# Rescheduling the post-lookup pipeline of the DLRM tower across TensorE, ScalarE and VectorE, with tile 0 advanced, Gram work interleaved with layer 1, and the last tile's product split done in parts

A Trainium2 kernel in raw Bass, reviewed for correctness before it was run.

## The reference

~~~python
import numpy as np
import jax
import jax.numpy as jnp
def _softmax(x, axis=-1):
    return jax.nn.softmax(x, axis=axis)
def _gelu(x):
    return jax.nn.gelu(x, approximate=True)
def _silu(x):
    return jax.nn.silu(x)
def _sigmoid(x):
    return jax.nn.sigmoid(x)
def _layernorm(x, axis=-1, eps=1e-05):
    m = jnp.mean(x, axis=axis, keepdims=True)
    v = jnp.var(x, axis=axis, keepdims=True)
    return (x - m) / jnp.sqrt(v + eps)
def _scatter_add(tgt, idx, src, axis=0):
    return tgt.at[idx].add(src)
def _segment_sum(src, seg, n):
    return jax.ops.segment_sum(src, seg, n)
kernel_name = 'mk_dlrm_tower_d1_rec_r8_d074cc'
def setup_inputs(seed: int=0):
    np.random.seed(seed)
    _w = jnp.asarray
    def _rec_inputs():
        import jax
        import jax.numpy as jnp
        _tk = jax.random.key(seed)
        ids = jnp.stack([jax.random.randint(jax.random.fold_in(_tk, 200 + f), (512,), 0, v, jnp.int32) for f, v in enumerate([125000, 12500, 1250, 1000, 1000, 1000, 12500, 1000, 1000, 1250, 1000, 12500, 1250, 1250, 12500, 12500, 1250, 1250, 12500, 12500, 1000, 1250, 12500, 1250, 1000, 1000])], axis=1)
        tbl_0 = 0.05 * jax.random.normal(jax.random.fold_in(_tk, 500 + 0), (125000, 128), jnp.float32)
        tbl_1 = 0.05 * jax.random.normal(jax.random.fold_in(_tk, 500 + 1), (12500, 128), jnp.float32)
        tbl_2 = 0.05 * jax.random.normal(jax.random.fold_in(_tk, 500 + 2), (1250, 128), jnp.float32)
        tbl_3 = 0.05 * jax.random.normal(jax.random.fold_in(_tk, 500 + 3), (1000, 128), jnp.float32)
        tbl_4 = 0.05 * jax.random.normal(jax.random.fold_in(_tk, 500 + 4), (1000, 128), jnp.float32)
        tbl_5 = 0.05 * jax.random.normal(jax.random.fold_in(_tk, 500 + 5), (1000, 128), jnp.float32)
        tbl_6 = 0.05 * jax.random.normal(jax.random.fold_in(_tk, 500 + 6), (12500, 128), jnp.float32)
        tbl_7 = 0.05 * jax.random.normal(jax.random.fold_in(_tk, 500 + 7), (1000, 128), jnp.float32)
        tbl_8 = 0.05 * jax.random.normal(jax.random.fold_in(_tk, 500 + 8), (1000, 128), jnp.float32)
        tbl_9 = 0.05 * jax.random.normal(jax.random.fold_in(_tk, 500 + 9), (1250, 128), jnp.float32)
        tbl_10 = 0.05 * jax.random.normal(jax.random.fold_in(_tk, 500 + 10), (1000, 128), jnp.float32)
        tbl_11 = 0.05 * jax.random.normal(jax.random.fold_in(_tk, 500 + 11), (12500, 128), jnp.float32)
        tbl_12 = 0.05 * jax.random.normal(jax.random.fold_in(_tk, 500 + 12), (1250, 128), jnp.float32)
        tbl_13 = 0.05 * jax.random.normal(jax.random.fold_in(_tk, 500 + 13), (1250, 128), jnp.float32)
        tbl_14 = 0.05 * jax.random.normal(jax.random.fold_in(_tk, 500 + 14), (12500, 128), jnp.float32)
        tbl_15 = 0.05 * jax.random.normal(jax.random.fold_in(_tk, 500 + 15), (12500, 128), jnp.float32)
        tbl_16 = 0.05 * jax.random.normal(jax.random.fold_in(_tk, 500 + 16), (1250, 128), jnp.float32)
        tbl_17 = 0.05 * jax.random.normal(jax.random.fold_in(_tk, 500 + 17), (1250, 128), jnp.float32)
        tbl_18 = 0.05 * jax.random.normal(jax.random.fold_in(_tk, 500 + 18), (12500, 128), jnp.float32)
        tbl_19 = 0.05 * jax.random.normal(jax.random.fold_in(_tk, 500 + 19), (12500, 128), jnp.float32)
        tbl_20 = 0.05 * jax.random.normal(jax.random.fold_in(_tk, 500 + 20), (1000, 128), jnp.float32)
        tbl_21 = 0.05 * jax.random.normal(jax.random.fold_in(_tk, 500 + 21), (1250, 128), jnp.float32)
        tbl_22 = 0.05 * jax.random.normal(jax.random.fold_in(_tk, 500 + 22), (12500, 128), jnp.float32)
        tbl_23 = 0.05 * jax.random.normal(jax.random.fold_in(_tk, 500 + 23), (1250, 128), jnp.float32)
        tbl_24 = 0.05 * jax.random.normal(jax.random.fold_in(_tk, 500 + 24), (1000, 128), jnp.float32)
        tbl_25 = 0.05 * jax.random.normal(jax.random.fold_in(_tk, 500 + 25), (1000, 128), jnp.float32)
        _rk = jax.random.fold_in(_tk, 7)
        r_bottom_output = -0.000520686 + 1.00062 * jax.random.normal(jax.random.fold_in(_rk, 101), (512, 128), jnp.float32)
        W_top1 = 0.0456912 * jax.random.normal(jax.random.fold_in(_tk, 801), (479, 512), jnp.float32)
        W_top2 = 0.0441942 * jax.random.normal(jax.random.fold_in(_tk, 802), (512, 256), jnp.float32)
        W_top3 = 0.0625 * jax.random.normal(jax.random.fold_in(_tk, 803), (256, 1), jnp.float32)
        b_top1 = jnp.zeros((512,), jnp.float32)
        b_top2 = jnp.zeros((256,), jnp.float32)
        return (r_bottom_output, ids, tbl_0, tbl_1, tbl_2, tbl_3, tbl_4, tbl_5, tbl_6, tbl_7, tbl_8, tbl_9, tbl_10, tbl_11, tbl_12, tbl_13, tbl_14, tbl_15, tbl_16, tbl_17, tbl_18, tbl_19, tbl_20, tbl_21, tbl_22, tbl_23, tbl_24, tbl_25, W_top1, b_top1, W_top2, b_top2, W_top3)
    r_bottom_output, ids, tbl_0, tbl_1, tbl_2, tbl_3, tbl_4, tbl_5, tbl_6, tbl_7, tbl_8, tbl_9, tbl_10, tbl_11, tbl_12, tbl_13, tbl_14, tbl_15, tbl_16, tbl_17, tbl_18, tbl_19, tbl_20, tbl_21, tbl_22, tbl_23, tbl_24, tbl_25, W_top1, b_top1, W_top2, b_top2, W_top3 = _rec_inputs()
    def _L0_rec_setup():
        import jax, jax.numpy as jnp
        import numpy as np
        NUM_FEATURES = 27
        _TRIU_I, _TRIU_J = np.triu_indices(NUM_FEATURES, k=1)
        key = jax.random.key(seed)
        k1, k2 = jax.random.split(key)
        bottom_output = jax.random.normal(k1, (2048, 128), dtype=jnp.float32)
        embeddings = jax.random.normal(k2, (2048, 26, 128), dtype=jnp.float32)
        return {'bottom_output': bottom_output, 'embeddings': embeddings}
    _L0_rec_all = _L0_rec_setup()
    _L0_rec_in = {k: v for k, v in _L0_rec_all.items() if k in ()}
    del _L0_rec_all
    return {'r_bottom_output': r_bottom_output, 'ids': ids, 'tbl_0': tbl_0, 'tbl_1': tbl_1, 'tbl_2': tbl_2, 'tbl_3': tbl_3, 'tbl_4': tbl_4, 'tbl_5': tbl_5, 'tbl_6': tbl_6, 'tbl_7': tbl_7, 'tbl_8': tbl_8, 'tbl_9': tbl_9, 'tbl_10': tbl_10, 'tbl_11': tbl_11, 'tbl_12': tbl_12, 'tbl_13': tbl_13, 'tbl_14': tbl_14, 'tbl_15': tbl_15, 'tbl_16': tbl_16, 'tbl_17': tbl_17, 'tbl_18': tbl_18, 'tbl_19': tbl_19, 'tbl_20': tbl_20, 'tbl_21': tbl_21, 'tbl_22': tbl_22, 'tbl_23': tbl_23, 'tbl_24': tbl_24, 'tbl_25': tbl_25, 'W_top1': W_top1, 'b_top1': b_top1, 'W_top2': W_top2, 'b_top2': b_top2, 'W_top3': W_top3}
def reference(r_bottom_output, ids, tbl_0, tbl_1, tbl_2, tbl_3, tbl_4, tbl_5, tbl_6, tbl_7, tbl_8, tbl_9, tbl_10, tbl_11, tbl_12, tbl_13, tbl_14, tbl_15, tbl_16, tbl_17, tbl_18, tbl_19, tbl_20, tbl_21, tbl_22, tbl_23, tbl_24, tbl_25, W_top1, b_top1, W_top2, b_top2, W_top3):
    import jax
    import jax.numpy as jnp
    def _L0_rec_ref(bottom_output, embeddings):
        import jax, jax.numpy as jnp
        import numpy as np
        NUM_FEATURES = 27
        _TRIU_I, _TRIU_J = np.triu_indices(NUM_FEATURES, k=1)
        all_emb = jnp.concatenate([bottom_output[:, None, :], embeddings], axis=1)
        gram = jnp.einsum('bfd,bgd->bfg', all_emb, all_emb)
        return gram[:, _TRIU_I, _TRIU_J]
    e = jnp.stack([tbl_0[ids[:, 0]], tbl_1[ids[:, 1]], tbl_2[ids[:, 2]], tbl_3[ids[:, 3]], tbl_4[ids[:, 4]], tbl_5[ids[:, 5]], tbl_6[ids[:, 6]], tbl_7[ids[:, 7]], tbl_8[ids[:, 8]], tbl_9[ids[:, 9]], tbl_10[ids[:, 10]], tbl_11[ids[:, 11]], tbl_12[ids[:, 12]], tbl_13[ids[:, 13]], tbl_14[ids[:, 14]], tbl_15[ids[:, 15]], tbl_16[ids[:, 16]], tbl_17[ids[:, 17]], tbl_18[ids[:, 18]], tbl_19[ids[:, 19]], tbl_20[ids[:, 20]], tbl_21[ids[:, 21]], tbl_22[ids[:, 22]], tbl_23[ids[:, 23]], tbl_24[ids[:, 24]], tbl_25[ids[:, 25]]], axis=1)
    z = _L0_rec_ref(r_bottom_output, e)
    z = z.reshape(z.shape[0], -1)
    h = jnp.concatenate([z, r_bottom_output], axis=1)
    h = jnp.maximum(h @ W_top1 + b_top1, 0.0)
    h = jnp.maximum(h @ W_top2 + b_top2, 0.0)
    y = h @ W_top3
    return y
_drawn_inputs = setup_inputs
def setup_inputs(seed=0):
    import zlib
    import numpy as np
    out = dict(_drawn_inputs(seed))
    spreads = {'b_top1': (0.0, 0.1), 'b_top2': (0.0, 0.1)}
    factors = {}
    for name, (base, spread) in spreads.items():
        noise = np.random.default_rng([zlib.crc32(name.encode()), seed]).standard_normal(out[name].shape)
        drawn = base * np.exp(spread * noise) if base else spread * noise
        out[name] = jnp.asarray(drawn.astype(out[name].dtype))
    for name, factor in factors.items():
        out[name] = (out[name] * factor).astype(out[name].dtype)
    return out
~~~

## The kernel before

This version passed the check below.

~~~python
import concourse.bass as bass
from concourse import mybir
from contextlib import ExitStack
B = 512
D = 128
TABLES = 26
FEATURES = TABLES + 1
TILES = B // 128
LAST = TILES - 1
GROUPS = 32
BANK_GROUPS = GROUPS // 2
ROWS = COLS = FEATURES - 1
KTILES = 4
FIRST = FEATURES - 4 * KTILES
TURNS = [(range(FIRST + 4 * j, FIRST + 4 * j + 4), FIRST + 3 + 4 * j, j, 0) for j in range(4)] + [
    (range(7, 11), 10, 0, 14),
    (range(3, 7), 6, 1, 18),
    (range(1, 3), 2, 2, 22)]
SECOND_TURN = {j: n for n, (_, _, j, row) in enumerate(TURNS) if row}
BIAS_QUADRANT, BIAS_ROW = 3, 31
N1, N2 = 512, 256
K2 = N1 // 128
LOOKED_UP = [3, 4, 5, 7, 8, 10, 20, 24, 25]
LOOKED = len(LOOKED_UP)
VOCAB = 1000
VP = 125
VP_MAIN = VP // 16 * 16
VK = VOCAB // VP
FIRST_CHUNKS = 2
RING = 3
HOT_RING = 14
CHUNKS = KTILES + 1 + 2
CHUNK_RING = 2 * RING
SLOT_TABLE = [None] + LOOKED_UP + [f for f in range(TABLES) if f not in LOOKED_UP]
def dve_tiles(i):
    return VK - 1 - i % 2
def act_tiles_before(i):
    return i * VK - sum(dve_tiles(j) for j in range(i))
BANKS = [range(g, min(g + 4, FEATURES)) for g in range(LOOKED + 1, FEATURES, 4)]
def tower(nc, bottom, ids, hot_ids, tables, w1, w2, b2, w3, out):
    fp32, fp32r, i32 = mybir.dt.float32, mybir.dt.float32r, mybir.dt.int32
    ALU, ACT = mybir.AluOpType, mybir.ActivationFunctionType
    ctx = ExitStack()
    with ctx:
        def sb(name, shape, dt=fp32):
            return ctx.enter_context(nc.sbuf_tensor(name, shape, dt))
        def pb(name, shape):
            return ctx.enter_context(nc.psum_tensor(name, shape, fp32))
        def sem(name):
            return ctx.enter_context(nc.semaphore(name))
        idx = sb("idx", [128, TILES * TABLES], i32)
        hot = sb("hot", [128, RING, B], i32)
        row0 = sb("row0", [VP, 1], i32)
        row0f = sb("row0f", [VP, 1])
        minus_k = sb("minus_k", [VP, 2])
        tab = sb("tab", [128, RING, VK, D])
        tab_hi = sb("tab_hi", [VP, 2, VK, D], fp32r)
        tab_lo = sb("tab_lo", [VP, 2, VK, D], fp32r)
        square = sb("square", [VP, B])
        onehot = sb("onehot", [VP, HOT_RING, B], fp32r)
        bot = sb("bot", [128, TILES, D])
        emb = sb("emb", [128, 2, TABLES - LOOKED, D])
        embT_flat = sb("embT", [128, TILES * 128 * FEATURES + 8])
        embT = embT_flat[:, 0:TILES * 128 * FEATURES].rearrange("d (t p f) -> d t p f", p=128, f=FEATURES)
        bot_hi = sb("bot_hi", [128, TILES, 128], fp32r)
        bot_lo = sb("bot_lo", [128, TILES, 128], fp32r)
        sel = sb("sel", [128, len(TURNS), 4, 32])
        rows = sb("rows", [128, 2, COLS, GROUPS])
        prod_hi = sb("prod_hi", [128, KTILES, 128], fp32r)
        prod_lo = sb("prod_lo", [128, KTILES, 128], fp32r)
        w_hi = sb("w_hi", [128, CHUNKS, N1], fp32r)
        w_lo = sb("w_lo", [128, CHUNKS, N1], fp32r)
        b2s = sb("b2s", [1, N2])
        w3s = sb("w3s", [128, N2])
        b2_hi = sb("b2_hi", [1, N2], fp32r)
        b2_lo = sb("b2_lo", [1, N2], fp32r)
        ones = sb("ones", [128, 128])
        ones_r = sb("ones_r", [1, 128], fp32r)
        ident = sb("ident", [128, 128])
        h1 = sb("h1", [128, N1])
        h1T_hi = sb("h1T_hi", [128, K2, 128], fp32r)
        h1T_lo = sb("h1T_lo", [128, K2, 128], fp32r)
        h2w = sb("h2w", [128, N2])
        y = sb("y", [128, TILES])
        pT = [pb(f"pT{i}", [128, 512]) for i in range(2)]
        pG = [pb(f"pG{i}", [128, 2, 512]) for i in range(2)]
        pH1 = pb("pH1", [128, N1])
        pH2 = pb("pH2", [128, N2])
        s_ids = sem("s_ids")
        s_hotids = [sem(f"s_hotids{i}") for i in range(LOOKED)]
        s_tab = [sem(f"s_tab{i}") for i in range(LOOKED)]
        s_tab0_rest = sem("s_tab0_rest")
        s_bot = sem("s_bot")
        s_w = [sem(f"s_w{c}") for c in range(CHUNKS)]
        s_small = sem("s_small")
        s_b2 = sem("s_b2")
        s_ident0 = sem("s_ident0")
        s_ident = sem("s_ident")
        s_row0 = sem("s_row0")
        s_row0f = sem("s_row0f")
        s_rel = sem("s_rel")
        s_ones = sem("s_ones")
        s_pad = sem("s_pad")
        s_sel0 = sem("s_sel0")
        s_sel = sem("s_sel")
        s_prod1 = sem("s_prod1")
        s_row = [[sem(f"s_row{t}_{k}") for k in range(len(BANKS))] for t in range(TILES)]
        s_tabhi = sem("s_tabhi")
        s_tablo = sem("s_tablo")
        s_hotv = sem("s_hotv")
        s_sq = sem("s_sq")
        s_hota = sem("s_hota")
        s_look = sem("s_look")
        s_lookc = sem("s_lookc")
        s_bank = sem("s_bank")
        s_bankv = sem("s_bankv")
        s_banka = sem("s_banka")
        s_bothi = sem("s_bothi")
        s_botlo = sem("s_botlo")
        s_whi = sem("s_whi")
        s_wlo = sem("s_wlo")
        s_gram = sem("s_gram")
        s_rowsa = sem("s_rowsa")
        s_rowsv = sem("s_rowsv")
        s_turn = sem("s_turn")
        s_phi = sem("s_phi")
        s_plo = sem("s_plo")
        s_l1 = sem("s_l1")
        s_h1 = sem("s_h1")
        s_h1p = sem("s_h1p")
        s_h1hi = sem("s_h1hi")
        s_h1lo = sem("s_h1lo")
        s_l2 = sem("s_l2")
        s_y = sem("s_y")
        s_out = sem("s_out")
        block = ctx.enter_context(nc.Block())
        w1_hi, w1_lo = w_hi[:, 0:KTILES + 1, :], w_lo[:, 0:KTILES + 1, :]
        w2_hi, w2_lo = (w[:, KTILES + 1:, :].rearrange("p c (k n) -> p (c k) n", n=N2) for w in (w_hi, w_lo))
        def bank_slots(t, i):
            slots = BANKS[i]
            return embT[:, t, :, slots[0]:slots[-1] + 1].rearrange("d p f -> d f p")
        def bank(t, i):
            return pT[(t * len(BANKS) + i) % 2][:, 0:128 * len(BANKS[i])].rearrange(
                "d (f p) -> d f p", p=128)
        def hot_rows(i, k):
            return onehot[:, (i * VK + k) % HOT_RING, :]
        def wait_hot_free(engine, i, k):
            if i * VK + k >= HOT_RING:
                engine.wait_ge(s_look, i * VK + k - HOT_RING + 1)
        def chunk(c):
            table = (LOOKED + (c % CHUNK_RING) // 2) % RING
            return tab[:, table, VK // 2 * (c % 2):VK // 2 * (c % 2 + 1), :].rearrange("p k d -> p (k d)")
        def even(t, i):
            return (t * len(BANKS) + i) % 2 == 0
        def gram_blocks(t):
            return pG[t % 2][:, :, 0:BANK_GROUPS * COLS].rearrange("p b (i c) -> p b i c", c=COLS)
        def h1_turned(t, half):
            return pG[t % 2][:, half, 0:256].rearrange("p (k b) -> p k b", b=128)
        def products(t):
            return pG[t % 2][:, 0, :].rearrange("r (k p) -> r k p", p=128)
        def copy_rows(copy, t, half):
            return copy(rows[:, t % 2, :, BANK_GROUPS * half:BANK_GROUPS * (half + 1)],
                        gram_blocks(t)[:, half, :, :].rearrange("r i c -> r c i"))
        def h1_parts(t):
            if t < LAST:
                return [(pH1[:, :], slice(0, N1))]
            return [(pH1[:, 0:N1 // 2], slice(0, N1 // 2)), (pT[1][:, 0:N1 // 2], slice(N1 // 2, N1))]
        @block.sync
        def _(sp):
            def load_table(i, p0, p1, k0, k1, loaded):
                sp.dma_start(tab[p0:p1, i % RING, k0:k1, :], tables[LOOKED_UP[i]].rearrange(
                    "(p k) d -> p k d", k=VK)[p0:p1, k0:k1, :]).then_inc(loaded, 16)
            def load_lookup(i):
                if i >= RING:
                    sp.wait_ge(s_look, (i - RING + 1) * VK)
                sp.dma_start(hot[:, i % RING, :], hot_ids[i:i + 1, :].broadcast_to([128, B])).then_inc(s_hotids[i], 16)
                load_table(i, 0, VP_MAIN, 0, VK, s_tab[i])
                load_table(i, VP_MAIN, VP, 0, VK, s_tab[i])
            def load_weights(c):
                if c < CHUNK_RING:
                    sp.wait_ge(s_look, (LOOKED - RING + c // 2 + 1) * VK)
                else:
                    sp.wait_ge(s_wlo, c - CHUNK_RING + 1)
                if c <= KTILES:
                    dst, src = chunk(c), w1[:, c, :]
                else:
                    dst = chunk(c).rearrange("p (k n) -> p k n", n=N2)
                    src = w2.rearrange("(k p) n -> p k n", p=128)[:, 2 * (c - KTILES - 1):2 * (c - KTILES), :]
                sp.dma_start(dst, src).then_inc(s_w[c], 16)
            sp.dma_start(idx[:, :], ids.rearrange("(p t) f -> p (t f)", t=TILES)).then_inc(s_ids, 16)
            load_table(0, 0, VP_MAIN, 0, VK // 2, s_tab[0])
            load_table(0, VP_MAIN, VP, 0, VK, s_tab[0])
            load_table(0, 0, VP_MAIN, VK // 2, VK, s_tab0_rest)
            sp.dma_start(bot[:, :, :], bottom.rearrange("(p t) d -> p t d", t=TILES)).then_inc(s_bot, 16)
            load_lookup(1)
            load_lookup(2)
            sp.dma_start(b2s[:, :], b2.unsqueeze(0)).then_inc(s_small, 16)
            sp.dma_start(w3s[:, :], w3.rearrange("n o -> o n").broadcast_to([128, N2])).then_inc(s_small, 16)
            for i in range(RING, LOOKED):
                load_lookup(i)
            for c in range(CHUNKS):
                load_weights(c)
            sp.wait_ge(s_y, TILES)
            sp.dma_start(out.rearrange("(p t) o -> p (t o)", t=TILES), y[:, :]).then_inc(s_out, 16)
            sp.wait_ge(s_out, 16)
        @block.gpsimd
        def _(pool):
            nc.gpsimd.iota(row0[:, :], [[0, 1]], base=0, channel_multiplier=VK).then_inc(s_row0, 1)
            nc.gpsimd.memset(ident[:, :], 0.0).then_inc(s_ident0, 1)
            pool.wait_ge(s_ident0, 1)
            nc.gpsimd.affine_select(out=ident[:, :], in_=ident[:, :], compare_op=ALU.not_equal, fill=1.0,
                                    base=0, pattern=[[-1, 128]], channel_multiplier=1).then_inc(s_ident, 1)
            pool.wait_ge(s_ids, 16)
            for t in range(TILES):
                for i, slots in enumerate(BANKS):
                    if t >= 2:
                        pool.wait_ge(s_bank, 1 + (t - 2) * len(BANKS) + i + 1)
                    for g in slots:
                        f = SLOT_TABLE[g]
                        c = t * TABLES + f
                        nc.gpsimd.indirect_dma_start(
                            out=emb[:, t % 2, g - LOOKED - 1, :], out_offset=None, in_=tables[f],
                            in_offset=bass.IndirectOffsetOnAxis(ap=idx[:, c:c + 1], axis=0),
                        ).then_inc(s_row[t][i], 16)
        @block.vector
        def _(dve):
            def copy_bank(t, i):
                if even(t, i):
                    dve.wait_ge(s_bank, 1 + t * len(BANKS) + i + 1)
                    nc.vector.tensor_copy(bank_slots(t, i), bank(t, i)).then_inc(s_bankv, 1)
            def subtract(lo, whole, hi):
                return nc.vector.tensor_tensor(lo, whole, hi, ALU.subtract)
            def low_products(t):
                if t > 0:
                    dve.wait_ge(s_l1, t)
                else:
                    dve.wait_ge(s_prod1, 2)
                dve.wait_ge(s_phi, t + 1)
                subtract(prod_lo[0:127, :, :], products(t)[0:127, :, :], prod_hi[0:127, :, :]).then_inc(s_plo, 1)
            def second_rows(t):
                dve.wait_ge(s_gram, 2 * t + 2)
                if t >= 2:
                    dve.wait_ge(s_turn, t - 1)
                copy_rows(nc.vector.tensor_copy, t, 1).then_inc(s_rowsv, 1)
            def low_weights(c0, c1):
                for c in range(c0, c1):
                    dve.wait_ge(s_whi, c + 1)
                    subtract(w_lo[:, c, :], chunk(c), w_hi[:, c, :]).then_inc(s_wlo, 1)
            def low_h1(t):
                for half in range(2):
                    dve.wait_ge(s_h1hi, 2 * t + half + 1)
                    if t > 0:
                        dve.wait_ge(s_l2, t)
                    subtract(h1T_lo[:, 2 * half:2 * half + 2, :], h1_turned(t, half),
                             h1T_hi[:, 2 * half:2 * half + 2, :]).then_inc(s_h1lo, 1)
            def layer3(t):
                dve.wait_ge(s_l2, t + 1)
                if t > 0:
                    dve.wait_ge(s_y, t)
                nc.vector.scalar_tensor_tensor(out=h2w[:, :], in0=pH2[:, :], scalar=0.0, in1=w3s[:, :],
                                               op0=ALU.max, op1=ALU.mult, accum_out=y[:, t:t + 1]).then_inc(s_y, 1)
            for m in range(2):
                nc.vector.memset(minus_k[:, m:m + 1], -float(VK - 2 + m))
            nc.vector.memset(ones[:, :], 1.0).then_inc(s_ones, 1)
            nc.vector.memset(embT_flat[:, TILES * 128 * FEATURES:], 0.0).then_inc(s_pad, 1)
            nc.vector.memset(prod_lo[:, :, :].bitcast(fp32), 0.0).then_inc(s_prod1, 1)
            nc.vector.memset(sel[:, :, :, :], 0.0).then_inc(s_sel0, 1)
            dve.wait_ge(s_row0, 1)
            nc.vector.tensor_copy(row0f[:, :], row0[:, :]).then_inc(s_row0f, 1)
            dve.wait_ge(s_sel0, 1)
            dve.wait_ge(s_ident, 1)
            for n, (_, features, j, row) in enumerate(TURNS):
                nc.vector.tensor_copy(sel[:, n, :, row:row + features], ident[:, :].rearrange(
                    "r (s f) -> r s f", f=32)[:, :, 0:features]).then_inc(s_sel, 1)
            dve.wait_ge(s_row0f, 1)
            for i in range(LOOKED):
                dve.wait_ge(s_hotids[i], 16)
                nc.vector.tensor_scalar(hot[0:VP, i % RING, :], hot[0:VP, i % RING, :], row0f[:, :], None,
                                        ALU.subtract).then_inc(s_rel, 1)
                dve.wait_ge(s_rel, i + 1)
                for k in range(dve_tiles(i)):
                    wait_hot_free(dve, i, k)
                    nc.vector.tensor_scalar(hot_rows(i, k), hot[0:VP, i % RING, :], float(k), None,
                                            ALU.is_equal).then_inc(s_hotv, 1)
                dve.wait_ge(s_tabhi, i + 2)
                if i >= 2:
                    dve.wait_ge(s_look, (i - 1) * VK)
                subtract(tab_lo[:, i % 2, :, :], tab[0:VP, i % RING, :, :], tab_hi[:, i % 2, :, :]).then_inc(s_tablo, 1)
                if 2 <= i < 2 + len(BANKS):
                    copy_bank(0, i - 2)
            low_weights(0, FIRST_CHUNKS)
            for i in range(LOOKED - 2, len(BANKS)):
                copy_bank(0, i)
            dve.wait_ge(s_bothi, 1)
            subtract(bot_lo[:, :, :], embT[:, :, :, 0], bot_hi[:, :, :]).then_inc(s_botlo, 1)
            dve.wait_ge(s_small, 32)
            nc.vector.tensor_copy(ones_r[:, :], ones[0:1, :]).then_inc(s_b2, 1)
            nc.vector.tensor_copy(b2_hi[:, :], b2s[:, :]).then_inc(s_b2, 1)
            dve.wait_ge(s_b2, 2)
            subtract(b2_lo[:, :], b2s[:, :], b2_hi[:, :]).then_inc(s_b2, 1)
            copy_bank(1, 0)
            copy_bank(1, 1)
            low_weights(2, 3)
            copy_bank(1, 2)
            copy_bank(1, 3)
            low_weights(3, 4)
            copy_bank(1, 4)
            low_weights(4, KTILES + 1)
            second_rows(0)
            low_products(0)
            second_rows(1)
            low_weights(KTILES + 1, CHUNKS)
            low_products(1)
            copy_bank(2, 0)
            low_h1(0)
            layer3(0)
            low_h1(1)
            copy_bank(2, 2)
            layer3(1)
            copy_bank(2, 4)
            second_rows(2)
            low_products(2)
            low_h1(2)
            layer3(2)
            copy_bank(3, 1)
            copy_bank(3, 3)
            second_rows(3)
            low_products(3)
            low_h1(3)
            layer3(3)
        @block.scalar
        def _(act):
            def copy_bank(t, i):
                if not even(t, i):
                    act.wait_ge(s_bank, 1 + t * len(BANKS) + i + 1)
                    nc.scalar.copy(bank_slots(t, i), bank(t, i)).then_inc(s_banka, 1)
            def start_lookup(i):
                if i >= 2:
                    act.wait_ge(s_look, (i - 1) * VK)
                step = VK // 2 if i == 0 else VK
                for k in range(0, VK, step):
                    if k == 0:
                        act.wait_ge(s_tab[i], 32)
                    else:
                        act.wait_ge(s_tab0_rest, 16)
                    nc.scalar.copy(tab_hi[:, i % 2, k:k + step, :], tab[0:VP, i % RING, k:k + step, :]).then_inc(s_tabhi, 1)
                act.wait_ge(s_rel, i + 1)
                for k in range(dve_tiles(i), VK):
                    n = act_tiles_before(i) + k - dve_tiles(i)
                    if n > 0:
                        act.wait_ge(s_hota, n)
                    nc.scalar.activation(square[:, :], hot[0:VP, i % RING, :], ACT.Square,
                                         bias=minus_k[:, k - VK + 2:k - VK + 3]).then_inc(s_sq, 1)
                    act.wait_ge(s_sq, n + 1)
                    wait_hot_free(act, i, k)
                    nc.scalar.activation(hot_rows(i, k), square[:, :], ACT.Relu,
                                         bias=ones[0:VP, 0:1], scale=-1.0).then_inc(s_hota, 1)
            def high_weights(c0, c1):
                for c in range(c0, c1):
                    act.wait_ge(s_w[c], 16)
                    nc.scalar.copy(w_hi[:, c, :], chunk(c)).then_inc(s_whi, 1)
            def high_products(t):
                if t > 0:
                    act.wait_ge(s_l1, t)
                act.wait_ge(s_turn, t + 1)
                nc.scalar.copy(prod_hi[0:127, :, :], products(t)[0:127, :, :]).then_inc(s_phi, 1)
            def first_rows(t):
                act.wait_ge(s_gram, 2 * t + 1)
                if t >= 2:
                    act.wait_ge(s_turn, t - 1)
                copy_rows(nc.scalar.copy, t, 0).then_inc(s_rowsa, 1)
            def relu(t, halves=(0, 1)):
                for half in halves:
                    act.wait_ge(s_l1, t + 1 if t < LAST else t + 1 + half)
                    if t > 0:
                        act.wait_ge(s_h1p, 2 * (t - 1) + half + 1)
                    cols = slice(N1 // 2 * half, N1 // 2 * (half + 1))
                    psum = pH1[:, cols] if t < LAST else h1_parts(t)[half][0]
                    nc.scalar.activation(h1[:, cols], psum, ACT.Relu).then_inc(s_h1, 1)
            def high_h1(t, halves=(0, 1)):
                for half in halves:
                    act.wait_ge(s_h1p, 2 * t + half + 1)
                    if t > 0:
                        act.wait_ge(s_l2, t)
                    nc.scalar.copy(h1T_hi[:, 2 * half:2 * half + 2, :], h1_turned(t, half)).then_inc(s_h1hi, 1)
            act.dma_start(hot[:, 0, :], hot_ids[0:1, :].broadcast_to([128, B])).then_inc(s_hotids[0], 16)
            act.wait_ge(s_ones, 1)
            nc.scalar.copy(prod_hi[:, :, :], ones[:, :].unsqueeze(1).broadcast_to([128, KTILES, 128])).then_inc(s_prod1, 1)
            start_lookup(0)
            for i in range(LOOKED):
                if i + 1 < LOOKED:
                    start_lookup(i + 1)
                else:
                    high_weights(0, FIRST_CHUNKS)
                if i == 0:
                    act.wait_ge(s_bank, 1)
                    nc.scalar.copy(embT[:, :, :, 0], pT[1][:, :].rearrange("d (t p) -> d t p", p=128)).then_inc(s_banka, 1)
                act.wait_ge(s_look, (i + 1) * VK)
                nc.scalar.copy(embT[:, :, :, 1 + i], pG[i % 2][:, 0, :].rearrange(
                    "d (t p) -> d t p", p=128)).then_inc(s_lookc, 1)
                if 0 < i <= len(BANKS):
                    copy_bank(0, i - 1)
            act.wait_ge(s_banka, 1)
            nc.scalar.copy(bot_hi[:, :, :], embT[:, :, :, 0]).then_inc(s_bothi, 1)
            copy_bank(1, 0)
            copy_bank(1, 1)
            high_weights(2, 3)
            copy_bank(1, 2)
            copy_bank(1, 3)
            high_weights(3, 4)
            copy_bank(1, 4)
            high_weights(4, KTILES + 1)
            act.wait_ge(s_prod1, 2)
            first_rows(0)
            first_rows(1)
            high_products(0)
            high_weights(KTILES + 1, CHUNKS)
            relu(0)
            high_products(1)
            high_h1(0)
            relu(1)
            copy_bank(2, 1)
            high_h1(1)
            copy_bank(2, 3)
            first_rows(2)
            high_products(2)
            copy_bank(3, 0)
            relu(2)
            high_h1(2)
            copy_bank(3, 2)
            copy_bank(3, 4)
            first_rows(3)
            high_products(3)
            for half in range(2):
                relu(3, [half])
                high_h1(3, [half])
        @block.tensor
        def _(pe):
            def transpose_bank(t, i):
                slots = BANKS[i]
                pe.wait_ge(s_row[t][i], 16 * len(slots))
                n = (t * len(BANKS) + i) // 2
                if not even(t, i):
                    pe.wait_ge(s_banka, 1 + n)
                elif n > 0:
                    pe.wait_ge(s_bankv, n)
                for m, g in enumerate(slots):
                    last = nc.tensor.transpose(bank(t, i)[:, m, :], emb[:, t % 2, g - LOOKED - 1, :], ident[:, :])
                last.then_inc(s_bank, 1)
            def gram(t, half):
                if half == 0:
                    copied = (t + 1) * len(BANKS)
                    pe.wait_ge(s_bankv, (copied + 1) // 2)
                    pe.wait_ge(s_banka, 1 + copied // 2)
                for i in range(BANK_GROUPS):
                    for s in range(4):
                        p = GROUPS * s + half * BANK_GROUPS + i
                        first = (t * 128 + p) * FEATURES
                        last = nc.tensor.matmul(gram_blocks(t)[32 * s:32 * s + 32, half, i, :],
                                                embT_flat[:, first:first + 32], embT[:, t, p, 1:FEATURES],
                                                start=True, stop=True)
                last.then_inc(s_gram, 1)
            def turn(t):
                if t == 0:
                    pe.wait_ge(s_sel, len(TURNS))
                pe.wait_ge(s_rowsa, t + 1)
                pe.wait_ge(s_rowsv, t + 1)
                for s in range(4):
                    for n, (columns, _, j, row) in enumerate(TURNS):
                        c = columns[0] - 1
                        last = nc.tensor.matmul(products(t)[32 * j:32 * j + 32, 0:len(columns), 32 * s:32 * s + 32],
                                                sel[:, n, s, :], rows[:, t % 2, c:c + len(columns), :],
                                                start=row == 0, stop=SECOND_TURN.get(j, n) == n)
                last.then_inc(s_turn, 1)
            def high_terms(psum, a_hi, b_hi, b_lo, start, ready):
                for k in range(b_hi.shape[1]):
                    ready(k)
                    nc.tensor.matmul(psum, a_hi[:, k, :], b_hi[:, k, :], start=start and k == 0, stop=False)
                    nc.tensor.matmul(psum, a_hi[:, k, :], b_lo[:, k, :], start=False, stop=False)
            def low_terms(psum, a_lo, b_hi, stop, ready):
                K = b_hi.shape[1]
                for k in range(K):
                    ready(k)
                    last = nc.tensor.matmul(psum, a_lo[:, k, :], b_hi[:, k, :], start=False, stop=stop and k == K - 1)
                return last
            def layer1_bottom(t):
                if t == 0:
                    pe.wait_ge(s_wlo, KTILES + 1)
                    pe.wait_ge(s_bothi, 1)
                    pe.wait_ge(s_botlo, 1)
                else:
                    pe.wait_ge(s_h1, 2 * t)
                for psum, cols in h1_parts(t):
                    high_terms(psum, bot_hi[:, t:t + 1, :], w1_hi[:, KTILES:, cols], w1_lo[:, KTILES:, cols], True,
                               lambda k: None)
                    low_terms(psum, bot_lo[:, t:t + 1, :], w1_hi[:, KTILES:, cols], False, lambda k: None)
            def layer1_high(t, part):
                psum, cols = part
                high_terms(psum, prod_hi, w1_hi[:, 0:KTILES, cols], w1_lo[:, 0:KTILES, cols], False,
                           lambda k: pe.wait_ge(s_phi, t + 1))
            def layer1_low(t, part):
                psum, cols = part
                low_terms(psum, prod_lo, w1_hi[:, 0:KTILES, cols], True,
                          lambda k: pe.wait_ge(s_plo, t + 1)).then_inc(s_l1, 1)
            def layer1_products(t):
                for part in h1_parts(t):
                    layer1_high(t, part)
                    layer1_low(t, part)
            def transpose_h1(t, halves=(0, 1)):
                for half in halves:
                    pe.wait_ge(s_h1, 2 * t + half + 1)
                    for n in range(2):
                        col = 128 * (2 * half + n)
                        last = nc.tensor.transpose(h1_turned(t, half)[:, n, :], h1[:, col:col + 128], ident[:, :])
                    last.then_inc(s_h1p, 1)
            def layer2_high(t, half):
                if half == 0:
                    if t == 0:
                        pe.wait_ge(s_wlo, CHUNKS)
                        pe.wait_ge(s_b2, 3)
                    else:
                        pe.wait_ge(s_y, t)
                    nc.tensor.matmul(pH2[:, :], ones_r[:, :], b2_hi[:, :], start=True, stop=False)
                    nc.tensor.matmul(pH2[:, :], ones_r[:, :], b2_lo[:, :], start=False, stop=False)
                tiles = slice(2 * half, 2 * half + 2)
                high_terms(pH2[:, :], h1T_hi[:, tiles, :], w2_hi[:, tiles, :], w2_lo[:, tiles, :], False,
                           lambda k: pe.wait_ge(s_h1hi, 2 * t + half + 1))
            def layer2_low(t, half):
                tiles = slice(2 * half, 2 * half + 2)
                last = low_terms(pH2[:, :], h1T_lo[:, tiles, :], w2_hi[:, tiles, :], half == 1,
                                 lambda k: pe.wait_ge(s_h1lo, 2 * t + half + 1))
                if half == 1:
                    last.then_inc(s_l2, 1)
            def layer2(t):
                for half in range(2):
                    layer2_high(t, half)
                for half in range(2):
                    layer2_low(t, half)
            for i in range(LOOKED):
                if i >= 2:
                    pe.wait_ge(s_lookc, i - 1)
                for k in range(VK):
                    pe.wait_ge(s_tabhi, i + 1 if i == 0 and k < VK // 2 else i + 2)
                    if k < dve_tiles(i):
                        pe.wait_ge(s_hotv, i * VK - act_tiles_before(i) + k + 1)
                    else:
                        pe.wait_ge(s_hota, act_tiles_before(i) + k - dve_tiles(i) + 1)
                    nc.tensor.matmul(pG[i % 2][:, 0, :], tab_hi[:, i % 2, k, :], hot_rows(i, k),
                                     start=(k == 0), stop=False)
                pe.wait_ge(s_tablo, i + 1)
                for k in range(VK):
                    nc.tensor.matmul(pG[i % 2][:, 0, :], tab_lo[:, i % 2, k, :], hot_rows(i, k),
                                     start=False, stop=(k == VK - 1)).then_inc(s_look, 1)
                if i == 0:
                    pe.wait_ge(s_ident, 1)
                    pe.wait_ge(s_bot, 16)
                    for t in range(TILES):
                        last = nc.tensor.transpose(pT[1][:, 128 * t:128 * (t + 1)], bot[:, t, :], ident[:, :])
                    last.then_inc(s_bank, 1)
                elif i <= len(BANKS):
                    transpose_bank(0, i - 1)
            transpose_bank(1, 0)
            transpose_bank(1, 1)
            pe.wait_ge(s_lookc, LOOKED)
            pe.wait_ge(s_pad, 1)
            gram(0, 0)
            transpose_bank(1, 2)
            transpose_bank(1, 3)
            transpose_bank(1, 4)
            gram(0, 1)
            gram(1, 0)
            turn(0)
            gram(1, 1)
            layer1_bottom(0)
            layer1_products(0)
            turn(1)
            transpose_bank(2, 0)
            transpose_h1(0)
            layer1_bottom(1)
            layer1_products(1)
            transpose_bank(2, 1)
            layer2(0)
            transpose_h1(1)
            transpose_bank(2, 2)
            layer2(1)
            transpose_bank(2, 3)
            transpose_bank(2, 4)
            gram(2, 0)
            gram(2, 1)
            turn(2)
            transpose_bank(3, 0)
            layer1_bottom(2)
            layer1_products(2)
            transpose_h1(2)
            layer2(2)
            transpose_bank(3, 1)
            transpose_bank(3, 2)
            transpose_bank(3, 3)
            transpose_bank(3, 4)
            gram(3, 0)
            gram(3, 1)
            layer1_bottom(3)
            turn(3)
            first, second = h1_parts(3)
            layer1_high(3, first)
            layer1_low(3, first)
            layer1_high(3, second)
            transpose_h1(3, [0])
            layer1_low(3, second)
            layer2_high(3, 0)
            transpose_h1(3, [1])
            layer2_low(3, 0)
            layer2_high(3, 1)
            layer2_low(3, 1)
def weight_rows():
    import numpy as np
    zero = FEATURES * (FEATURES - 1) // 2 + D + 1
    feature = [0] + [f + 1 for f in SLOT_TABLE[1:]]
    rows = np.full((4, 32, KTILES + 1), zero)
    place = {(f, g): (j, row + f, k) for columns, features, j, row in TURNS
             for k, g in enumerate(columns) for f in range(min(features, g))}
    for (f, g), at in place.items():
        a, b = sorted((feature[f], feature[g]))
        rows[at] = a * (2 * FEATURES - a - 1) // 2 + b - a - 1
    rows[BIAS_QUADRANT, BIAS_ROW, 0] = zero - 1
    rows = rows.reshape(128, KTILES + 1)
    rows[:, KTILES] = zero - 1 - D + np.arange(D)
    return rows
def kernel(**inputs):
    import numpy as np
    import concourse.bacc as bacc
    from concourse import mybir
    from concourse.bass_utils import run_bass_kernel_spmd as run
    nc = bacc.Bacc("TRN2", target_bir_lowering=False, num_devices=1)
    w1 = np.asarray(inputs["W_top1"])
    b1 = np.asarray(inputs["b_top1"])
    ids = np.asarray(inputs["ids"])
    arrays = {"bottom": inputs["r_bottom_output"], "ids": ids}
    arrays["hot_ids"] = ids.reshape(128, TILES, TABLES).transpose(2, 1, 0)[LOOKED_UP].reshape(LOOKED, B)
    arrays.update({f"tbl_{f}": inputs[f"tbl_{f}"] for f in range(TABLES)})
    arrays["w1"] = np.concatenate([w1, b1[None], np.zeros_like(b1[None])])[weight_rows()]
    arrays.update({"w2": inputs["W_top2"], "b2": inputs["b_top2"], "w3": inputs["W_top3"]})
    arrays = {name: np.ascontiguousarray(a) for name, a in arrays.items()}
    aps = {name: nc.dram_tensor(name, a.shape, mybir.dt.from_np(a.dtype), kind="ExternalInput").ap()
           for name, a in arrays.items()}
    out = nc.dram_tensor("out", (B, 1), mybir.dt.float32, kind="ExternalOutput").ap()
    tower(nc, aps["bottom"], aps["ids"], aps["hot_ids"], [aps[f"tbl_{f}"] for f in range(TABLES)],
          aps["w1"], aps["w2"], aps["b2"], aps["w3"], out)
    r = run(nc, [arrays], core_ids=[0])
    return r.results[0]["out"]
~~~

## The change

The change shortens the dependent chain after the table lookups. Tile 0's Gram, turn and layer 1 start earlier, and tile 1's Gram matmuls are cut into quarters that fill TensorE while ScalarE and VectorE prepare the high and low product halves. For the last tile, the high/low split of the products is done in two parts of two k-tiles each, so layer 1 can start on the first part while the second is still being split. The first loads also wait for the ids, so that the row gathers can begin as early as possible.

~~~diff
--- before.py
+++ after.py
@@ -187,8 +187,9 @@
                     dst = chunk(c).rearrange("p (k n) -> p k n", n=N2)
                     src = w2.rearrange("(k p) n -> p k n", p=128)[:, 2 * (c - KTILES - 1):2 * (c - KTILES), :]
                 sp.dma_start(dst, src).then_inc(s_w[c], 16)
             sp.dma_start(idx[:, :], ids.rearrange("(p t) f -> p (t f)", t=TILES)).then_inc(s_ids, 16)
+            sp.wait_ge(s_ids, 16)
             load_table(0, 0, VP_MAIN, 0, VK // 2, s_tab[0])
             load_table(0, VP_MAIN, VP, 0, VK, s_tab[0])
             load_table(0, 0, VP_MAIN, VK // 2, VK, s_tab0_rest)
             sp.dma_start(bot[:, :, :], bottom.rearrange("(p t) d -> p t d", t=TILES)).then_inc(s_bot, 16)
@@ -229,15 +230,16 @@
                     dve.wait_ge(s_bank, 1 + t * len(BANKS) + i + 1)
                     nc.vector.tensor_copy(bank_slots(t, i), bank(t, i)).then_inc(s_bankv, 1)
             def subtract(lo, whole, hi):
                 return nc.vector.tensor_tensor(lo, whole, hi, ALU.subtract)
-            def low_products(t):
+            def low_products(t, part=None):
+                ks = slice(0, KTILES) if part is None else slice(2 * part, 2 * part + 2)
                 if t > 0:
                     dve.wait_ge(s_l1, t)
                 else:
                     dve.wait_ge(s_prod1, 2)
-                dve.wait_ge(s_phi, t + 1)
-                subtract(prod_lo[0:127, :, :], products(t)[0:127, :, :], prod_hi[0:127, :, :]).then_inc(s_plo, 1)
+                dve.wait_ge(s_phi, t + 1 + (part or 0))
+                subtract(prod_lo[0:127, ks, :], products(t)[0:127, ks, :], prod_hi[0:127, ks, :]).then_inc(s_plo, 1)
             def second_rows(t):
                 dve.wait_ge(s_gram, 2 * t + 2)
                 if t >= 2:
                     dve.wait_ge(s_turn, t - 1)
@@ -300,33 +302,31 @@
             subtract(b2_lo[:, :], b2s[:, :], b2_hi[:, :]).then_inc(s_b2, 1)
             copy_bank(1, 0)
             copy_bank(1, 1)
             low_weights(2, 3)
-            copy_bank(1, 2)
+            second_rows(0)
             copy_bank(1, 3)
-            low_weights(3, 4)
-            copy_bank(1, 4)
-            low_weights(4, KTILES + 1)
-            second_rows(0)
+            low_weights(3, KTILES + 1)
             low_products(0)
+            low_weights(KTILES + 1, CHUNKS)
             second_rows(1)
-            low_weights(KTILES + 1, CHUNKS)
+            low_h1(0)
+            layer3(0)
             low_products(1)
             copy_bank(2, 0)
-            low_h1(0)
-            layer3(0)
+            copy_bank(2, 2)
             low_h1(1)
-            copy_bank(2, 2)
             layer3(1)
             copy_bank(2, 4)
             second_rows(2)
             low_products(2)
+            copy_bank(3, 1)
             low_h1(2)
             layer3(2)
-            copy_bank(3, 1)
             copy_bank(3, 3)
             second_rows(3)
-            low_products(3)
+            for part in range(2):
+                low_products(3, part)
             low_h1(3)
             layer3(3)
         @block.scalar
         def _(act):
@@ -358,13 +358,14 @@
             def high_weights(c0, c1):
                 for c in range(c0, c1):
                     act.wait_ge(s_w[c], 16)
                     nc.scalar.copy(w_hi[:, c, :], chunk(c)).then_inc(s_whi, 1)
-            def high_products(t):
+            def high_products(t, part=None):
+                ks = slice(0, KTILES) if part is None else slice(2 * part, 2 * part + 2)
                 if t > 0:
                     act.wait_ge(s_l1, t)
                 act.wait_ge(s_turn, t + 1)
-                nc.scalar.copy(prod_hi[0:127, :, :], products(t)[0:127, :, :]).then_inc(s_phi, 1)
+                nc.scalar.copy(prod_hi[0:127, ks, :], products(t)[0:127, ks, :]).then_inc(s_phi, 1)
             def first_rows(t):
                 act.wait_ge(s_gram, 2 * t + 1)
                 if t >= 2:
                     act.wait_ge(s_turn, t - 1)
@@ -382,8 +383,9 @@
                     act.wait_ge(s_h1p, 2 * t + half + 1)
                     if t > 0:
                         act.wait_ge(s_l2, t)
                     nc.scalar.copy(h1T_hi[:, 2 * half:2 * half + 2, :], h1_turned(t, half)).then_inc(s_h1hi, 1)
+            act.wait_ge(s_ids, 16)
             act.dma_start(hot[:, 0, :], hot_ids[0:1, :].broadcast_to([128, B])).then_inc(s_hotids[0], 16)
             act.wait_ge(s_ones, 1)
             nc.scalar.copy(prod_hi[:, :, :], ones[:, :].unsqueeze(1).broadcast_to([128, KTILES, 128])).then_inc(s_prod1, 1)
             start_lookup(0)
@@ -404,34 +406,33 @@
             nc.scalar.copy(bot_hi[:, :, :], embT[:, :, :, 0]).then_inc(s_bothi, 1)
             copy_bank(1, 0)
             copy_bank(1, 1)
             high_weights(2, 3)
+            first_rows(0)
             copy_bank(1, 2)
-            copy_bank(1, 3)
-            high_weights(3, 4)
+            high_weights(3, KTILES + 1)
+            act.wait_ge(s_prod1, 2)
+            high_products(0)
             copy_bank(1, 4)
-            high_weights(4, KTILES + 1)
-            act.wait_ge(s_prod1, 2)
-            first_rows(0)
+            high_weights(KTILES + 1, CHUNKS)
             first_rows(1)
-            high_products(0)
-            high_weights(KTILES + 1, CHUNKS)
             relu(0)
+            high_h1(0)
             high_products(1)
-            high_h1(0)
+            copy_bank(2, 1)
             relu(1)
-            copy_bank(2, 1)
+            copy_bank(2, 3)
             high_h1(1)
-            copy_bank(2, 3)
             first_rows(2)
+            copy_bank(3, 0)
             high_products(2)
-            copy_bank(3, 0)
             relu(2)
             high_h1(2)
             copy_bank(3, 2)
             copy_bank(3, 4)
             first_rows(3)
-            high_products(3)
+            for part in range(2):
+                high_products(3, part)
             for half in range(2):
                 relu(3, [half])
                 high_h1(3, [half])
         @block.tensor
@@ -446,21 +447,22 @@
                     pe.wait_ge(s_bankv, n)
                 for m, g in enumerate(slots):
                     last = nc.tensor.transpose(bank(t, i)[:, m, :], emb[:, t % 2, g - LOOKED - 1, :], ident[:, :])
                 last.then_inc(s_bank, 1)
-            def gram(t, half):
-                if half == 0:
+            def gram(t, half, quarters=(0, 1)):
+                if half == 0 and quarters[0] == 0:
                     copied = (t + 1) * len(BANKS)
                     pe.wait_ge(s_bankv, (copied + 1) // 2)
                     pe.wait_ge(s_banka, 1 + copied // 2)
-                for i in range(BANK_GROUPS):
+                for i in range(BANK_GROUPS // 2 * quarters[0], BANK_GROUPS // 2 * (quarters[-1] + 1)):
                     for s in range(4):
                         p = GROUPS * s + half * BANK_GROUPS + i
                         first = (t * 128 + p) * FEATURES
                         last = nc.tensor.matmul(gram_blocks(t)[32 * s:32 * s + 32, half, i, :],
                                                 embT_flat[:, first:first + 32], embT[:, t, p, 1:FEATURES],
                                                 start=True, stop=True)
-                last.then_inc(s_gram, 1)
+                if quarters[-1] == 1:
+                    last.then_inc(s_gram, 1)
             def turn(t):
                 if t == 0:
                     pe.wait_ge(s_sel, len(TURNS))
                 pe.wait_ge(s_rowsa, t + 1)
@@ -493,16 +495,18 @@
                 for psum, cols in h1_parts(t):
                     high_terms(psum, bot_hi[:, t:t + 1, :], w1_hi[:, KTILES:, cols], w1_lo[:, KTILES:, cols], True,
                                lambda k: None)
                     low_terms(psum, bot_lo[:, t:t + 1, :], w1_hi[:, KTILES:, cols], False, lambda k: None)
-            def layer1_high(t, part):
+            def parts_to(t, k):
+                return t + 1 if t < LAST else t + 1 + k // 2
+            def layer1_high(t, part, k0=0, k1=KTILES):
                 psum, cols = part
-                high_terms(psum, prod_hi, w1_hi[:, 0:KTILES, cols], w1_lo[:, 0:KTILES, cols], False,
-                           lambda k: pe.wait_ge(s_phi, t + 1))
+                high_terms(psum, prod_hi[:, k0:k1, :], w1_hi[:, k0:k1, cols], w1_lo[:, k0:k1, cols], False,
+                           lambda k: pe.wait_ge(s_phi, parts_to(t, k0 + k)))
             def layer1_low(t, part):
                 psum, cols = part
                 low_terms(psum, prod_lo, w1_hi[:, 0:KTILES, cols], True,
-                          lambda k: pe.wait_ge(s_plo, t + 1)).then_inc(s_l1, 1)
+                          lambda k: pe.wait_ge(s_plo, parts_to(t, k))).then_inc(s_l1, 1)
             def layer1_products(t):
                 for part in h1_parts(t):
                     layer1_high(t, part)
                     layer1_low(t, part)
@@ -563,38 +567,43 @@
             transpose_bank(1, 1)
             pe.wait_ge(s_lookc, LOOKED)
             pe.wait_ge(s_pad, 1)
             gram(0, 0)
+            gram(0, 1)
             transpose_bank(1, 2)
+            turn(0)
             transpose_bank(1, 3)
             transpose_bank(1, 4)
-            gram(0, 1)
-            gram(1, 0)
-            turn(0)
-            gram(1, 1)
             layer1_bottom(0)
-            layer1_products(0)
+            whole, = h1_parts(0)
+            gram(1, 0, [0])
+            layer1_high(0, whole, 0, 2)
+            gram(1, 0, [1])
+            layer1_high(0, whole, 2, 4)
+            gram(1, 1, [0])
+            layer1_low(0, whole)
+            gram(1, 1, [1])
+            transpose_h1(0)
             turn(1)
+            layer2(0)
             transpose_bank(2, 0)
-            transpose_h1(0)
             layer1_bottom(1)
             layer1_products(1)
             transpose_bank(2, 1)
-            layer2(0)
+            transpose_bank(2, 2)
             transpose_h1(1)
-            transpose_bank(2, 2)
+            transpose_bank(2, 3)
             layer2(1)
-            transpose_bank(2, 3)
             transpose_bank(2, 4)
             gram(2, 0)
             gram(2, 1)
+            transpose_bank(3, 0)
             turn(2)
-            transpose_bank(3, 0)
             layer1_bottom(2)
             layer1_products(2)
+            transpose_bank(3, 1)
             transpose_h1(2)
             layer2(2)
-            transpose_bank(3, 1)
             transpose_bank(3, 2)
             transpose_bank(3, 3)
             transpose_bank(3, 4)
             gram(3, 0)
~~~

## The check

The check is the build for the chip, then a run in the instruction-level simulator with its race detector on. The run must end, and the outputs must be finite and agree with the reference within bounds. The ways it can end:

A. it passes
B. a data race: two accesses to the same memory (SBUF, PSUM or DRAM) that nothing orders, a PSUM bank conflict among them
C. a semaphore race: a wait that different increments can meet, or an increment or clear that is not ordered with a wait and can change what the wait sees
D. deadlock or hang: instructions wait on each other for ever, whether the build finds the cycle, the simulator stops, or the run times out
E. NaN or inf turns up in an output or on the way
F. wrong values: finite, but they differ from the reference by more than the check allows
G. a read of memory that was never written or still holds another tile's data, or an access out of bounds
H. the build refuses the kernel: no space, an operand or instruction that the hardware rules do not allow, or a check of the builder such as low-precision accumulation
I. the chip stops the program with an error

## The review, before the run

**Deadlock.** The four orders were walked together.
- `turn(0)` needs `first_rows(0)` and `second_rows(0)`. Both now precede anything that depends on the turn, and `gram(0, 1)` is issued before it.
- `gram(1, 0, [0])` waits for `s_bankv` 5 and `s_banka` 6. The sixth is ACT's `copy_bank(1, 4)`, behind `high_products(0)`, which needs only `s_turn` 1.
- `layer1_bottom(0)` needs `s_wlo` 5. DVE reaches it before `low_products(0)`, and ACT supplies `s_whi` 5 before its turn wait.
- `second_rows(1)` needs `s_gram` 4, which follows `layer1_low(0)`. That needs `s_plo` 1, earlier on DVE.
- `layer2(0)` needs `s_wlo` 7 and `s_h1lo` 2, both ahead of `layer3(0)`.
- Tiles 2 and 3: banks 12, 14, 16 and 18 find `s_bankv` 6, 7, 8 and 9. Banks 13, 15, 17 and 19 find `s_banka` 7, 8, 9 and 10. No cycle was found.

**Semaphore counts.** Only the second quarter increments `s_gram`, so it still rises by two per tile. `s_phi` and `s_plo` reach 3 after tile 2, then 4 and 5. `parts_to(3, k)` gives 4, 4, 5, 5. `s_l1` ends at 5, as `relu(3, [half])` expects. Each of these counters has one producing engine, in order. The new `s_ids` waits are plain.

**SBUF reuse.**
- `rows` has two slots and keeps the `s_turn` guard.
- `prod_hi` and `prod_lo` are rewritten only after `s_l1`. In tile 3 the parts written are disjoint from the parts TensorE reads.
- Row 127 keeps its initial ones and zeros; the `s_prod1` wait still precedes `high_products(0)`.
- The 32-wide Gram read past sample 127 touches slots 0–4 of the next tile, slot 0 written by ScalarE's copy of the bottom output and slots 1–4 by the lookups; for the last tile it touches the zeroed pad.

**PSUM reuse.**
- `transpose_h1(0)` overwrites `pG[0]` after `s_h1`, which follows `s_l1` and `s_plo`.
- `gram(2, *)` follows `s_h1lo` 2 through `layer2(0)`.
- `gram(1, *)` uses `pG[1]`, and the open layer 1 accumulation is in `pH1`, so no start flag clears another group's bits.
- `pT[1]` is reused for tile 3 after `s_banka` 11.

**Least trusted place: the split products of tile 3.** `products(t)` is `pG[t % 2][:, 0, :]`, 512 fp32 per partition, exactly one 2 KiB bank. Splitting it with `slice(2 * part, 2 * part + 2)` gives columns 0–255 and 256–511 of the same bank.

ACT finishes `high_products(3, 0)` and raises `s_phi` to 4. Its next instruction, `high_products(3, 1)`, waits only for `s_l1` 3 and `s_turn` 4, both already met, and reads columns 256–511 of `pG[1]` bank 0.

DVE's `low_products(3, 0)` is released by `s_phi` 4 and reads columns 0–255 of that bank on the same partitions 0–126. Nothing orders these two reads. Only `low_products(3, 1)`, which waits for 5, comes after ACT's second read.

The Trainium skill's "PSUM — Partial Sum Buffer" counts two engines on one bank and quadrant as a collision, read against read and disjoint columns included.

The previous version had no such pair. DVE waited for the whole ACT copy of the products. `h1_turned` halves and the two row halves lie in separate banks, and `pT[0]` and `pT[1]` are divided between DVE and ACT. If the detector applies the bank rule to reads, this pair is reported. If it demands a write, the kernel passes.

**Numerics and build.** The accumulation order within each `pH1` sum is unchanged, and the slices have legal shapes and partitions. No new unwritten read appears.

Chances: A 0.31, B 0.62, C 0.01, D 0.02, E 0.005, F 0.015, G 0.01, H 0.01, I 0.00.

Forecast: B

## The result

The version failed with a data race.

~~~text
PsumBankConflict: PSUM bank conflict (core 0): DVE READ(pG1) and the earlier Activation READ(pG1) both use PSUM bank 4, partitions 0-31, and nothing orders them: the earlier instruction is Activation instruction #87 and engine DVE is only synchronized with Activation instructions through #86. Two engines may not access one 2048-byte PSUM bank within the same 32-partition quadrant at the same time, reads included and whether or not their bytes overlap (here partitions 0-126 on Activation and 0-126 on DVE): the bank is one single-ported RAM per partition and the hardware does not arbitrate. On trn2 the NEFF runs to completion and NRT reports TRAINIUM_NC_ERROR_TYPE_PSUM_COLLISION (NRT_EXEC_COMPLETED_WITH_ERR, code 1004), a colliding read can return corrupted data and a colliding Activation or DVE write is mostly dropped; measured for every pairing of a PE write, an Activation read or write and a DVE read or write in one block, clean across quadrants and across banks. Order the two with a semaphore wait, or put them on different banks. (neuron-cc's scheduler fences such pairs, in a pass concourse does not run; Tile serializes the accesses to each PSUM bank.)
Prior Instruction I-823 : ACT TensorCopy wait:S[s_turn]>=4 out=[dt.float32r@prod_hi_set+256:[[512, 127], [1, 256]]] in=[dt.float32@pG1_set+256:[[1024, 127], [1, 256]]]  update:S[s_phi]++1
Current Instruction I-593 : DVE TensorTensor wait:S[s_phi]>=4 out=[dt.float32r@prod_lo_set:[[512, 127], [1, 256]]] in=[dt.float32@pG1_set:[[1024, 127], [1, 256]], dt.float32r@prod_hi_set:[[512, 127], [1, 256]]] op=AluOpType.subtract  update:S[s_plo]++1
~~~

## The repair

A later version passed the same check. Against the failing version:

~~~diff
--- before.py
+++ after.py
@@ -237,7 +237,7 @@
                     dve.wait_ge(s_l1, t)
                 else:
                     dve.wait_ge(s_prod1, 2)
-                dve.wait_ge(s_phi, t + 1 + (part or 0))
+                dve.wait_ge(s_phi, t + 1 if part is None else t + 2)
                 subtract(prod_lo[0:127, ks, :], products(t)[0:127, ks, :], prod_hi[0:127, ks, :]).then_inc(s_plo, 1)
             def second_rows(t):
                 dve.wait_ge(s_gram, 2 * t + 2)
~~~

## Why

**The fault.** The change splits tile 3's product split into two parts. On ScalarE the loop `for part in range(2):` calls `high_products(3, part)`, and each call copies `products(t)[0:127, ks, :]` and increments `s_phi`. On VectorE `low_products(3, part)` waits with `dve.wait_ge(s_phi, t + 1 + (part or 0))`, so part 0 waits for 4 and part 1 for 5.

**The counts.** `s_phi` gets one increment from each of tiles 0, 1 and 2, which makes 3. Tile 3's two copies raise it to 4 and then 5. Part 0 of the subtraction is therefore released as soon as part 0 of the copy is done.

At that moment ScalarE's next instruction is part 1 of the copy. Its waits, `act.wait_ge(s_l1, t)` and `act.wait_ge(s_turn, t + 1)`, were already met for part 0. So it runs with nothing between it and VectorE's part 0.

**The bank.** `products(t)` is `pG[t % 2][:, 0, :]`: 512 fp32 per partition, one 2 KiB bank of `pG[1]`. The two parts are columns 0–255 and 256–511 of that bank, on partitions 0–126 both times. They share no byte, but they share the bank and its quadrants.

**The message.** The two printed instructions are this pair.
- I-823 waits for `S[s_turn]>=4` and reads `pG1_set+256`: `high_products(3, 1)`.
- I-593 waits for `S[s_phi]>=4` and reads `pG1_set` from 0: `low_products(3, 0)`.

The message says that DVE is synchronized with Activation only through #86, while the read in question is #87. The wait for 4 covers the first copy and not the second. "partitions 0-31" is the quadrant reported; both reads span 0–126.

The version before the change waited for one copy of all four k-tiles, so ScalarE had no product read left when VectorE began.

**The repair.** One line changes: `dve.wait_ge(s_phi, t + 1 if part is None else t + 2)`. In tile 3 both parts now wait for 5, which comes only after ScalarE's second read has completed. The unsplit calls for tiles 0 to 2 keep `t + 1`.

ScalarE next touches this bank in `high_h1(3, [half])` with half 0. That needs `transpose_h1(3, [0])`, which needs `relu(3, [0])`. The relu waits for `s_l1` 4, raised by `layer1_low(3, first)`, which waits for `s_plo` 5 at its last two k-tiles. Both VectorE reads are therefore finished by then.

This cures the fault, because it adds a real order between the two engines. It gives up the overlap of VectorE's first subtraction with ScalarE's second copy. The rest of the split remains: `layer1_high(3, first)` can still start at `s_phi` 4, and `s_plo` still rises in two steps.

**What is not to blame.** The repaired version keeps the reordered streams, the Gram quarters, the `s_ids` waits and the SBUF slicing of `prod_hi` and `prod_lo`, and it passes. None of them caused the report.

**What is not settled.** No timing is shown, so it is unknown how far the two reads would overlap and what the split still gains after the repair. Putting the two parts in different banks might be another way out (not run).

## On a chip

Yes, if the two reads overlap in time: the Trainium skill's "PSUM — Partial Sum Buffer" reports measurements on trn2 in which a ScalarE read and a VectorE read of one bank and quadrant raised `PSUM_COLLISION` on 20 of 20 executes, disjoint columns included, and colliding readers mostly got wrong data. Here that could corrupt the products of tile 3 and so its outputs, with the run ending in status 1004. This kernel was not run on a chip, and whether these two short reads would overlap there is not shown.

## The review in hindsight

The review named the exact pair, `high_products(3, 1)` against `low_products(3, 0)`, and the forecast was right. The deciding step was to map `slice(2 * part, 2 * part + 2)` to columns 0–255 and 256–511 "of the same bank" and then to ask which ScalarE instruction the wait for 4 does not cover. Its release count of 4 for `low_products(3, 0)` is the one in the message.

One flaw is that it left the verdict on a condition: "If the detector applies the bank rule to reads, this pair is reported. If it demands a write, the kernel passes." The skill page it had just cited counts reads against reads, and the check's own list puts a PSUM bank conflict under B as an access pair that nothing orders. The 0.31 on a pass was more doubt than those two texts support.

## What to carry to other kernels

When one PSUM read is split into parts so that two engines can pipeline, check whether the parts still lie in one 2 KiB bank and the same 32-partition quadrants; disjoint columns do not keep two engines apart, and two reads conflict as well. For each weakened wait, list what the producing engine does next: a semaphore that covers part 0 says nothing about part 1. Ways to mend such a pair are to hold the second engine until the first has finished its reads, as the repair did, or to place the parts in different banks; after either, check the other accesses to those banks again.
